# A change to a kernel

A Trainium2 kernel in raw Bass. Each change is traced through the code before it is run; then its result is given, and at the end why.

## The inputs

From the reference program:

~~~python
kernel_name = 'mk_xattn_ffn_d2_seqx_r8_a0d6be'
~~~

The reference program's inputs, by name, type and shape:

~~~text
x: float32 [32, 64, 256]
ctx_2048: float32 [32, 64, 256]
L0_xattn_W_q: float32 [64, 512]
L0_xattn_W_kv: float32 [64, 1024]
L0_xattn_W_out: float32 [512, 64]
L0_xattn_b_out: float32 [64]
L0_ffn_Wg: float32 [256, 8]
L0_ffn_W1: float32 [8, 256, 352]
L0_ffn_W3: float32 [8, 256, 352]
L0_ffn_W2: float32 [8, 352, 256]
L0_ffn_sw1: float32 [256, 352]
L0_ffn_sw3: float32 [256, 352]
L0_ffn_sw2: float32 [352, 256]
L1_xattn_wq: float32 [256, 2048]
L1_xattn_wk: float32 [256, 512]
L1_xattn_wv: float32 [256, 512]
L1_xattn_wo: float32 [2048, 256]
L1_xattn_wk_ctx: float32 [256, 512]
L1_xattn_wv_ctx: float32 [256, 512]
L1_xattn_q_norm_w: float32 [128]
L1_xattn_k_norm_w: float32 [128]
L1_ffn_gate_w: float32 [256, 8]
L1_ffn_w_gate: float32 [8, 256, 176]
L1_ffn_w_up: float32 [8, 256, 176]
L1_ffn_w_down: float32 [8, 176, 256]
~~~

## The kernel

This version passes the check below. Parts that the changes do not touch are left out, as marked.

~~~python
from contextlib import ExitStack
import numpy as np
# ... lines 3 to 8 stand in the diff
AX = mybir.AxisListType
P = 128
NB = 32
S = 64
D = 256
TILES = NB * S // P
LN_EPS = 1e-5
class Scope:
    def __init__(self, nc, ctx):
        self.nc, self.ctx = nc, ctx
    def sb(self, name, shape, dt=F32):
        return self.ctx.enter_context(self.nc.sbuf_tensor(name, shape, dt))
    def ps(self, name, shape, dt=F32):
        return self.ctx.enter_context(self.nc.psum_tensor(name, shape, dt))
    def sem(self, name):
        sem = self.ctx.enter_context(self.nc.semaphore(name))
        SPENT.append(sem)
        return sem
SPENT = []
def clear_spent(nc, live):
    with nc.Block() as block:
        @block.gpsimd
        def _(pool):
            for sem in SPENT:
                if not any(sem is other for other in live):
                    pool.sem_clear(sem)
    SPENT.clear()
def wait(eng, sem, value):
    if isinstance(value, int) and value <= 0:
        return
    eng.wait_ge(sem, value)
# ... lines 40 to 42 left out
    def exists(self, i, j):
        return not isinstance(i, int) or 0 <= self.body * i + j < self.steps
# ... lines 45 to 54 left out
        for j in range(self.body):
            step(turns - 1, j)
        for j in range(self.lag):
            step(turns + j // self.body, j % self.body)
H0 = 8
E0 = 64
def first_weights(nc, W_q, W_kv, W_out, b_out, x, x_all, x_loaded, ident, score_w, out_w, bias0):
    scale = float(E0) ** -0.5
    with ExitStack() as ctx:
        s = Scope(nc, ctx)
# ... lines 65 to 70 stand in the diff
        w_loaded = s.sem("w_loaded")
        zeroed = s.sem("zeroed")
        ident_ready = s.sem("ident_ready")
        turned = s.sem("turned")
        wT_ready = s.sem("wT_ready")
        products = s.sem("products")
        stored = s.sem("stored")
        with nc.Block() as block:
            @block.sync
            def _(sp):
                sp.dma_start(w_in[:, 0:512], W_q).then_inc(w_loaded, 16)
                sp.dma_start(w_in[:, 512:1536], W_kv).then_inc(w_loaded, 16)
                sp.dma_start(wo_in[:], W_out.rearrange("(p k) n -> k p n", k=P)).then_inc(w_loaded, 16)
                for b in range(2):
                    sp.dma_start(bias0[b * S:(b + 1) * S, :],
                                 b_out.rearrange("(d o) -> d o", o=1)).then_inc(w_loaded, 16)
                xt = x.rearrange("(t b) d n -> (b d) t n", b=2)
                for c in range(4):
                    sp.dma_start(x_all[:, 4 * c:4 * c + 4, :], xt[:, 4 * c:4 * c + 4, :]).then_inc(x_loaded, 16)
            @block.gpsimd
            def _(pool):
                nc.gpsimd.memset(ident[:], 0.0).then_inc(zeroed, 1)
# ... lines 93 to 99 stand in the diff
                pe.wait_ge(ident_ready, 1)
                for c in range(12):
                    last = nc.tensor.transpose(ps_t[:, c, :], w_in[:, c * P:(c + 1) * P], ident[0:E0, 0:E0])
                last.then_inc(turned, 1)
                pe.wait_ge(wT_ready, 1)
                for h in range(H0):
                    r, pair = E0 * (h % 2), h // 2
                    for b in range(2):
                        nc.tensor.matmul(ps_a[b * E0:(b + 1) * E0, h % 2, pair, :], wT[r:r + E0, pair, :],
                                         wT[r:r + E0, 4 + pair, :], start=True, stop=True)
                for h in range(H0):
                    r, pair = E0 * (h % 2), h // 2
                    last = nc.tensor.matmul(ps_b[r:r + E0, h % 2, pair, :], wT[r:r + E0, 8 + pair, :],
                                            wo_in[r:r + E0, pair, :], start=True, stop=True)
                last.then_inc(products, 1)
            @block.vector
            def _(dve):
# ... lines 117 to 128 stand in the diff
def rows_rstd_stage(nc, x_all, x_loaded, mean_var, rstd, label):
    with ExitStack() as ctx:
        s = Scope(nc, ctx)
        stats = s.sb(f"stats_{label}", [P, TILES, 6])
        std = s.sb(f"std_{label}", [P, TILES])
        stats_done = s.sem(f"stats_done_{label}")
        var_done = s.sem(f"var_done_{label}")
        eps_done = s.sem(f"eps_done_{label}")
        sqrt_done = s.sem(f"sqrt_done_{label}")
        rstd_done = s.sem(f"rstd_done_{label}")
# ... lines 139 to 146 left out
                    dve.wait_ge(stats_done, t + 1)
                    nc.vector.bn_aggr(mean_var[:, t, :], stats[:, t, :]).then_inc(var_done, 1)
                dve.wait_ge(var_done, TILES)
                nc.vector.tensor_scalar(std[:], mean_var[:, :, 1], LN_EPS, None, ALU.add).then_inc(eps_done, 1)
                dve.wait_ge(sqrt_done, 1)
                nc.vector.reciprocal(rstd[:], rstd[:]).then_inc(rstd_done, 1)
            @block.scalar
            def _(act):
                act.wait_ge(eps_done, 1)
                nc.scalar.activation(rstd[:], std[:], ACT.Sqrt).then_inc(sqrt_done, 1)
# ... lines 157 to 170 stand in the diff
        probs = s.sb("probs", [P, 4, 4, D])
        probs_T = room[:, 0:8, :].rearrange("p (u r k) n -> p u r k n", u=2, r=2)
# ... lines 173 to 184 stand in the diff
        scores_done = s.sem("scores_done")
        max_ready = s.sem("max_ready")
        exp_ready = s.sem("exp_ready")
        rden_ready = s.sem("rden_ready")
        probs_ready = s.sem("probs_ready")
        turned = s.sem("probs_turned")
        turned_a = s.sem("turned_copied_by_act")
        turned_d = s.sem("turned_copied_by_dve")
        pv_done = s.sem("pv_done")
        heads_ready = s.sem("heads_ready")
# ... lines 195 to 201 stand in the diff
            return 2 * i + j // UNITS
        with nc.Block() as block:
            @block.sync
            def _(sp):
# ... lines 206 to 213 stand in the diff
                with sp.Fori(1, TILES // 2) as i:
                    for k in range(2):
# ... lines 216 to 223 stand in the diff
                    nc.gpsimd.tensor_tensor(p3, p3, rden[:, j % 4, :].unsqueeze(2).to_broadcast([P, 4, D]),
                                            ALU.mult).then_inc(probs_ready, 1)
# ... lines 226 to 241 stand in the diff
                    pe.wait_ge(ctx_loaded[k], 48 * (i + (j // BODY0) + 1))
                    wait(pe, x_updated, 2 * (t - 1))
                    wait(pe, heads_ready, BODY0 * i + j - UNITS - 3)
                    for c in range(2):
                        last = nc.tensor.transpose(ps_o[:, 1, c * P:(c + 1) * P],
                                                   ctx_tile[:, k, c * P:(c + 1) * P], ident[:])
# ... lines 248 to 261 stand in the diff
                    pe.wait_ge(probs_ready, g + 1)
                    wait(pe, turned_a, g)
                    wait(pe, turned_d, g)
                    for r in range(2):
                        for kb in range(2):
                            for qb in range(2):
                                last = nc.tensor.transpose(ps_pT[:, r, kb, qb * P:(qb + 1) * P],
                                                           probs[:, j % 4, 2 * r + qb, kb * P:(kb + 1) * P], ident[:])
                    last.then_inc(turned, 1)
                def values(i, j):
                    g, k, b = BODY0 * i + j, j // UNITS % 2, j % 2
                    pe.wait_ge(turned_a, g + 1)
                    pe.wait_ge(turned_d, g + 1)
                    pe.wait_ge(ctxT_ready, tile_of(i, j) + 1)
                    wait(pe, heads_ready, g)
                    if (j - 1) % UNITS >= UNITS - 2:
                        wait(pe, x_updated, 2 * tile_of(i, j - 1) + (j - 1) % 2 + 1)
                    if j % UNITS == 2:
                        pe.wait_ge(ctxT_ready, turn.at_most(tile_of(i, j) + 2, TILES))
                    for kb in range(2):
                        for r in range(2):
                            last = nc.tensor.matmul(ps_o[r * E0:(r + 1) * E0, 0, :],
                                                    ctx_T[:, k, kb, b * E0:(b + 1) * E0],
# ... lines 285 to 287 left out
                def output(i, j):
                    t, b = tile_of(i, j), j % 2
                    pe.wait_ge(heads_ready, BODY0 * i + j + 1)
                    wait(pe, x_updated, 2 * t + b)
                    for pr in range(4):
                        last = nc.tensor.matmul(ps_o[b * E0:(b + 1) * E0, 1, :], out_w[:, pr, :],
                                                heads[:, b, pr, :], start=(pr == 0), stop=(pr == 3),
                                                skip_group_check=True)
                    last.then_inc(out_done, 1)
                def step(i, j):
                    if exists(i, j):
# ... lines 299 to 305 stand in the diff
                    if exists(i, j - 2):
                        turn_probs(i, j - 2)
                    if exists(i, j - 3):
# ... lines 309 to 315 stand in the diff
                def copy_context(i, j):
                    t = tile_of(i, j)
# ... lines 318 to 323 stand in the diff
                    wait(act, turned, g - 3)
                    for c in range(4):
                        last = nc.scalar.activation(probs[:, j % 4, c, :], ps_s[:, j % 2, c, :], ACT.Exp,
                                                    bias=neg_max[:, j % 4, c:c + 1], scale=1.0,
                                                    accum_out=den[:, j % 4, c:c + 1])
                    last.then_inc(exp_ready, 1)
                def copy_turned(i, j):
                    g = BODY0 * i + j
                    act.wait_ge(turned, g + 1)
                    wait(act, pv_done, g - 1)
                    nc.scalar.copy(probs_T[:, j % 2, 0], ps_pT[:, 0]).then_inc(turned_a, 1)
                def copy_heads(i, j):
                    t, b = tile_of(i, j), j % 2
                    act.wait_ge(pv_done, BODY0 * i + j + 1)
                    wait(act, out_done, 2 * (t - 1) + b + 1)
                    nc.scalar.copy(heads[:, b, j // 2 % 4, :], ps_o[:, 0, :]).then_inc(heads_ready, 1)
# ... lines 340 to 345 stand in the diff
                        copy_turned(i, j - 2)
# ... lines 347 to 366 stand in the diff
                    wait(dve, exp_ready, g - 3)
                    nc.vector.tensor_reduce(neg_max[:, j % 4, :], ps_s[:, j % 2], AX.X, ALU.max,
                                            negate=True).then_inc(max_ready, 1)
                def copy_turned(i, j):
                    g = BODY0 * i + j
                    dve.wait_ge(turned, g + 1)
                    wait(dve, pv_done, g - 1)
                    nc.vector.tensor_copy(probs_T[:, j % 2, 1], ps_pT[:, 1]).then_inc(turned_d, 1)
                def denominators(i, j):
                    g = BODY0 * i + j
                    dve.wait_ge(exp_ready, g + 1)
                    wait(dve, probs_ready, g - 3)
                    nc.vector.reciprocal(rden[:, j % 4, :], den[:, j % 4, :]).then_inc(rden_ready, 1)
                def update(i, j):
                    t, b = tile_of(i, j), j % 2
                    r = slice(b * S, (b + 1) * S)
                    dve.wait_ge(out_done, 2 * t + b + 1)
                    nc.vector.scalar_tensor_tensor(x_all[r, t, :], ps_o[r, 1, :], bias0[r, 0:1], x_all[r, t, :],
                                                   ALU.add, ALU.add).then_inc(x_updated, 1)
# ... lines 386 to 403 stand in the diff
CHUNKS0 = [(0, 128), (128, 128), (256, 96)]
CAP = NB * S // E
SLOTS = E * CAP
FAR = 2 * SLOTS
def load_first_experts(eng, W1, W3, W2, w13, w2, loaded):
    for k in range(2):
        rows = slice(k * P, (k + 1) * P)
        for h, w in enumerate((W1, W3)):
            eng.dma_start(w13[:, k, :, h * HID0:(h + 1) * HID0],
# ... lines 413 to 423 left out
def logits_stage(nc, label, x_all, mean_var, rstd, ident, gate_w, gate_loaded, xn_all, logits):
    with ExitStack() as ctx:
        s = Scope(nc, ctx)
        rows = s.sb(f"rows_{label}", [P, 2, D])
        xT = s.sb(f"xT_{label}", [P, 2, D])
        ps_x = s.ps(f"ps_x_{label}", [P, 2, 512])
        ps_l = s.ps(f"ps_l_{label}", [P, 512])
# ... lines 431 to 437 left out
        exists = turn.exists
        with nc.Block() as block:
            @block.vector
            def _(dve):
                def step(i, j):
                    if exists(i, j):
                        t = 2 * i + j
                        wait(dve, turned, t - 1)
                        nc.vector.tensor_scalar(rows[:, j, :], x_all[:, t, :], mean_var[:, t, 0:1],
                                                column(rstd, t), ALU.subtract, ALU.mult).then_inc(rows_ready, 1)
# ... lines 448 to 473 left out
            def _(act):
                def step(i, j):
                    if exists(i, j):
# ... lines 477 to 479 left out
                        nc.scalar.copy(xT[:, j, :], ps_x[:, j, 0:D]).then_inc(xT_ready, 1)
# ... lines 481 to 485 left out
        self.eng, self.sem, self.n = eng, sem, 0
# ... lines 487 to 490 left out
def pick_first(link, nc, from_eight, values, best, ranked, rank, one_hot):
    wide = lambda a: a.unsqueeze(2).to_broadcast([P, TILES, E])
    per_expert = from_eight[:].unsqueeze(1).to_broadcast([P, TILES, E])
    link(nc.vector.tensor_reduce(best[:], values[:], AX.X, ALU.max))
    link(nc.vector.tensor_tensor(ranked[:], values[:], wide(best[:]), ALU.is_equal))
    link(nc.vector.tensor_tensor(ranked[:], ranked[:], per_expert, ALU.mult))
    link(nc.vector.tensor_reduce(rank[:], ranked[:], AX.X, ALU.min))
    link(nc.vector.tensor_tensor(one_hot[:], per_expert, wide(rank[:]), ALU.is_equal))
def first_routing(nc, logits, scatter_at, gather_at, gate):
    with ExitStack() as ctx:
        s = Scope(nc, ctx)
        BF = mybir.dt.bfloat16
        wide = lambda a: a.unsqueeze(2).to_broadcast([P, TILES, E])
# ... lines 504 to 518 left out
        ps_c = s.ps("r_ps_c", [P, 512])
# ... lines 520 to 526 left out
        with nc.Block() as block:
# ... lines 528 to 538 left out
            def _(dve):
# ... lines 540 to 543 left out
                nc.vector.tensor_tensor(shifted[:], logits[:], wide(best[:]), ALU.subtract).then_inc(shift_ready, 1)
# ... lines 545 to 548 left out
                link(nc.vector.tensor_tensor(ranked[:], one_hot[:], ps_c[:, 0:TILES * E].rearrange("p (t e) -> p t e", e=E),
                                             ALU.mult))
                link(nc.vector.tensor_reduce(pos[:], ranked[:], AX.X, ALU.add))
                link(nc.vector.tensor_scalar(keep[:], pos[:], float(CAP), None, ALU.is_le))
                link(nc.vector.tensor_tensor(gate[:], gate[:], keep[:], ALU.mult))
                link(nc.vector.tensor_scalar(slot[:], rank[:], float(CAP), float(E * CAP - 1), ALU.mult, ALU.add))
                link(nc.vector.tensor_tensor(slot[:], slot[:], pos[:], ALU.add))
                link(nc.vector.tensor_tensor(idx[:, 0, :], slot[:], far[:], ALU.subtract))
                link(nc.vector.tensor_tensor(idx[:, 0, :], idx[:, 0, :], keep[:], ALU.mult))
                link(nc.vector.tensor_tensor(idx[:, 0, :], idx[:, 0, :], far[:], ALU.add))
                link(nc.vector.tensor_scalar(idx[:, 1, :], slot[:], float(-(SLOTS - 1)), None, ALU.add))
                link(nc.vector.tensor_tensor(idx[:, 1, :], idx[:, 1, :], keep[:], ALU.mult))
# ... lines 561 to 577 left out
def first_ffn(nc, label, ident, weights, weights_loaded, x_all=None, xn_all=None, table=None, results=None, extra_pool=None):
    w13_of, w2_of = weights
    with ExitStack() as ctx:
        s = Scope(nc, ctx)
        rows = s.sb(f"rows_{label}", [P, 2, D])
        xT = s.sb(f"xT_{label}", [P, 2, D])
        hid = s.sb(f"hid_{label}", [P, 2, HID0])
        hT = s.sb(f"hT_{label}", [P, 2, 3, P])
        y = s.sb(f"y_{label}", [P, 2, D])
        ps_x = s.ps(f"ps_x_{label}", [P, 512])
        ps_h = s.ps(f"ps_h_{label}", [P, 2, 2, 512])
        ps_hT = s.ps(f"ps_hT_{label}", [P, 512])
        ps_y = s.ps(f"ps_y_{label}", [P, 512])
# ... lines 591 to 600 left out
        stored = [s.sem(f"stored{k}_{label}") for k in range(2)]
        each = 16 if table is not None else 1
        turn = Turns(2, TILES, 4, 2)
        exists = turn.exists
        with nc.Block() as block:
# ... lines 606 to 608 left out
            def _(sp):
                if table is None:
                    return
                def step(i, j):
# ... lines 613 to 616 left out
                    if exists(i, j - 3):
                        n = 2 * i + j - 3
                        sp.wait_ge(y_used, n + 1)
                        sp.dma_start(results[n], y[:, (j - 3) % 2, :]).then_inc(stored[(j - 3) % 2], 16)
# ... lines 621 to 625 left out
                for k in range(2):
                    sp.wait_ge(stored[k], 16 * TILES // 2)
            @block.tensor
            def _(pe):
# ... lines 630 to 653 left out
                def down(i, j):
# ... lines 655 to 657 left out
                    for c, (r0, w) in enumerate(CHUNKS0):
                        last = nc.tensor.matmul(ps_y[:, 0:D], hT[0:w, m, c, :], w2_of(i + j // 2, c)[0:w, :],
# ... lines 660 to 673 left out
            def _(act):
                def step(i, j):
                    if exists(i, j):
# ... lines 677 to 679 left out
                        nc.scalar.copy(xT[:, j, :], ps_x[:, 0:D]).then_inc(xT_ready, 1)
                    if exists(i, j - 2):
# ... lines 682 to 685 left out
                        nc.scalar.copy(hT[0:w, j, 2, :], ps_hT[0:w, 2 * P:3 * P])
                        nc.scalar.copy(hT[:, j, 0:2, :], ps_hT[:, 0:2 * P].rearrange("p (c n) -> p c n", c=2)).then_inc(hT_ready, 1)
# ... lines 688 to 695 left out
            def _(dve):
                def step(i, j):
# ... lines 698 to 701 left out
                    if exists(i, j - 1):
                        n, m = 2 * i + j - 1, (j - 1) % 2
                        dve.wait_ge(silu_ready, n + 1)
                        nc.vector.tensor_tensor(hid[:, m, :], hid[:, m, :], ps_h[:, m, 1, 0:HID0], ALU.mult).then_inc(hid_ready, 1)
                    if exists(i, j - 2):
                        n = 2 * i + j - 2
                        dve.wait_ge(y_done, n + 1)
                        if table is None:
                            nc.vector.tensor_tensor(x_all[:, n, :], x_all[:, n, :], ps_y[:, 0:D], ALU.add).then_inc(y_used, 1)
                        else:
                            wait(dve, stored[j], 16 * (i - 1))
                            nc.vector.tensor_copy(y[:, j, :], ps_y[:, 0:D]).then_inc(y_used, 1)
                turn.run(dve, step)
def first_experts(nc, x_all, mean_var, rstd, ident, Wg, shared_weights, w13, w2, loaded, table, results, table_zeroed,
                  prefetch):
    with ExitStack() as ctx:
        s = Scope(nc, ctx)
        xn_all = s.sb("xn_all_f", [P, TILES, D])
# ... lines 720 to 725 left out
        s2 = s.sb("s2", [P, 3, D])
# ... lines 727 to 750 left out
        with nc.Block() as block:
# ... lines 752 to 758 left out
            def _(dve):
                for t in range(TILES):
                    dve.wait_ge(gathered[t], 16)
                    nc.vector.scalar_tensor_tensor(x_all[:, t, :], xn_all[:, t, :], gate[:, t:t + 1], x_all[:, t, :],
                                                   ALU.mult, ALU.add).then_inc(added, 1)
H1 = 16
GROUPS = 4
DH = 128
HG = H1 // GROUPS
KEYS = 2 * S
# ... lines 769 to 780 left out
def rope_stage(nc, rope, q_norm, k_norm, tables, mask):
    with ExitStack() as ctx:
# ... lines 783 to 789 left out
        with nc.Block() as block:
            @block.sync
            def _(sp):
                for b in range(2):
                    sp.dma_start(angle[b * S:(b + 1) * S], rope.rearrange("c s d -> s c d")).then_inc(angle_loaded, 16)
                for n, v in enumerate((q_norm, k_norm)):
                    sp.dma_start(w[:, n, :], v.rearrange("(o d) -> o d", o=1).to_broadcast([P, DH])).then_inc(angle_loaded, 16)
            @block.vector
            def _(dve):
                dve.wait_ge(angle_loaded, 64)
                half = DH // 2
                link = Chain(dve, steps)
                link(nc.vector.tensor_scalar(w[:, 0, :], w[:, 0, :], float(DH) ** -0.5, None, ALU.mult))
                for n in range(2):
                    link(nc.vector.tensor_tensor(tables[:, n, 0, :], w[:, n, :], angle[:, 0, :], ALU.mult))
                    for a in range(2):
                        o = 1 - a
                        link(nc.vector.tensor_tensor(tables[:, n, 1, a * half:(a + 1) * half], w[:, n, o * half:(o + 1) * half],
                                                     angle[:, 1, a * half:(a + 1) * half], ALU.mult))
                link(nc.vector.tensor_copy(tables[0:S, 1, 0, :], w[0:S, 1, :]))
                link(nc.vector.memset(tables[0:S, 1, 1, :], 0.0))
            @block.gpsimd
            def _(pool):
                nc.gpsimd.memset(mask[:], 0.0).then_inc(zeros, 1)
                pool.wait_ge(zeros, 1)
                for h in range(2):
                    own = mask[h * S:(h + 1) * S, :, S:KEYS]
                    nc.gpsimd.affine_select(out=own, in_=own, compare_op=ALU.is_ge, fill=MASKED, base=0,
                                            pattern=[[0, 4], [-1, S]], channel_multiplier=1).then_inc(masked, 1)
def second_attention(nc, ctx_in, x_all, mean_var, rstd, ident, q_w, kv_w, o_w, loaded, tables, mask, prefetch):
    with ExitStack() as ctx:
# ... lines 821 to 824 left out
        rows = s.sb("a_rows", [P, 2, 2, D])
# ... lines 826 to 834 left out
        qT = s.sb("a_qT", [P, 2, GROUPS, 2, HG, S])
# ... lines 836 to 840 left out
        heads = s.sb("a_heads", [P, 2, HG, 2, S])
        ps_p = [s.ps(f"a_ps_p{n}", [P, 512]) for n in range(2)]
        ps_r = s.ps("a_ps_r", [P, 512])
        ps_s = s.ps("a_ps_s", [P, 4, KEYS])
        ps_pT = s.ps("a_ps_pT", [P, 4, P])
        ps_o = s.ps("a_ps_o", [P, 2, HG, S])
        ps_y = s.ps("a_ps_y", [P, 512])
        ps_x = s.ps("a_ps_x", [P, 512])
        ident_cast = s.sem("ident_cast")
        ctx_loaded = [s.sem(f"a_ctx_loaded{k}") for k in range(2)]
        xn_ready = s.sem("a_xn_ready")
# ... lines 852 to 864 left out
        scores_done = s.sem("a_scores_done")
# ... lines 866 to 876 left out
        exists = turn.exists
        src_tile = ctx_in.rearrange("(t b) d n -> (b d) t n", b=2)
# ... lines 879 to 882 left out
        with nc.Block() as block:
            @block.sync
            def _(sp):
                for k in range(2):
                    sp.dma_start(rows[:, k, 1, :], src_tile[:, k, :]).then_inc(ctx_loaded[k], 16)
                prefetch(sp)
                with sp.Fori(1, TILES // 2) as i:
                    for k in range(2):
                        sp.wait_ge(rows_turned, 2 * i + k - 1)
                        sp.dma_start(rows[:, k, 1, :], src_tile[:, 2 * i + k, :]).then_inc(ctx_loaded[k], 16)
            @block.gpsimd
            def _(pool):
                nc.gpsimd.memset(eps[:], RMS_EPS)
                nc.gpsimd.tensor_copy(ident_b[:], ident[:]).then_inc(ident_cast, 1)
                def rope(i, j, n):
# ... lines 898 to 902 left out
                    nc.gpsimd.tensor_tensor(turned_cos[:, n], turned_cos[:, n],
                                            inv_rms[:, 2 * (j % 2) + n, :].unsqueeze(2).to_broadcast([P, HG, DH]),
                                            ALU.mult).then_inc(roped[n], 1)
                def normalise(i, j):
                    u, m = BODY1 * i + j, j % 2
                    pool.wait_ge(rden_ready, u + 1)
                    nc.gpsimd.tensor_tensor(probs[:, m], probs[:, m], rden[:, m, :].unsqueeze(2).to_broadcast([P, 4, KEYS]),
                                            ALU.mult).then_inc(probs_ready, 1)
# ... lines 911 to 919 left out
            def _(pe):
                def turn_rows(i, j):
                    t, k = 2 * i + j // GROUPS, j // GROUPS % 2
                    pe.wait_ge(xn_ready, t + 1)
                    pe.wait_ge(ctx_loaded[k], 16 * (i + j // BODY1 + 1))
# ... lines 925 to 930 left out
                def project(i, j, n):
# ... lines 932 to 937 left out
                    if j % GROUPS < 2:
                        kind = 2 * (j % GROUPS)
                        for part in range(2):
                            for c in range(2):
                                last = nc.tensor.matmul(ps_p[n][part * S:(part + 1) * S, :],
                                                        rowsT[:, k, 1 - part, c, n * S:(n + 1) * S],
                                                        kv_w[:, kind + part, c, :], start=(c == 0), stop=(c == 1),
# ... lines 945 to 958 left out
                def score(i, j):
# ... lines 960 to 963 left out
                    nc.tensor.matmul(ps_s[:].rearrange("p a b -> p (a b)"), ident_b[:], mask[:].rearrange("p a b -> p (a b)"),
                                     start=True, stop=False)
                    for b in range(2):
                        for m in range(2):
                            last = nc.tensor.matmul(ps_s[:, 2 * b + m, :],
                                                    qT[:, k, g, b, 2 * m:2 * m + 2, :].rearrange("p h s -> p (h s)"),
                                                    kT[:, k, b, g, :], start=False, stop=(b == 1 and m == 1))
                    last.then_inc(scores_done, 1)
# ... lines 972 to 989 left out
                def output(i, j):
# ... lines 991 to 994 left out
                    for h in range(HG):
                        last = nc.tensor.matmul(ps_y[:, 0:D], heads[:, j % 2, h].rearrange("p b s -> p (b s)"),
# ... lines 997 to 1023 left out
            def _(act):
                def copy_rows(i, j):
# ... lines 1026 to 1028 left out
                    nc.scalar.copy(rowsT[:, k].rearrange("p a c n -> p (a c n)"), ps_x[:]).then_inc(rowsT_ready, 1)
                def keep_values(i, j, n):
# ... lines 1031 to 1033 left out
                    nc.scalar.copy(v[:, k, n, :], ps_p[n][:]).then_inc(v_kept[n], 1)
# ... lines 1035 to 1039 left out
                def inverse(i, j, n):
                    r, c = rope_steps(i, j), 2 * (j % 2) + n
                    act.wait_ge(summed[n], r + 1)
                    nc.scalar.activation(log_sq[:, c, :], mean_sq[:, c, :], ACT.Ln, bias=eps[:, 0:1],
                                         scale=1.0 / DH).then_inc(log_done, 1)
                    act.wait_ge(log_done, 2 * r + n + 1)
                    wait(act, roped[n], r - 1)
                    nc.scalar.activation(inv_rms[:, c, :], log_sq[:, c, :], ACT.Exp, scale=-0.5).then_inc(inv_ready[n], 1)
                def keep_rope(i, j, n):
                    k, r = j // GROUPS % 2, rope_steps(i, j)
                    act.wait_ge(rope_turned[n], r + 1)
                    if j % GROUPS == 0:
                        nc.scalar.copy(kT[:, k, n].rearrange("p g n -> p (g n)"), ps_r[:]).then_inc(rope_kept[n], 1)
                    else:
                        g = 2 * (j % GROUPS - 2) + n
                        nc.scalar.copy(qT[:, k, g].rearrange("p b h s -> p h b s"),
                                       ps_r[:].rearrange("p (h b s) -> p h b s", h=HG, b=2)).then_inc(rope_kept[n], 1)
                def exponents(i, j):
# ... lines 1058 to 1060 left out
                    for a in range(4):
                        last = nc.scalar.activation(probs[:, m, a, :], ps_s[:, a, :], ACT.Exp, bias=neg_max[:, m, a:a + 1],
                                                    scale=1.0, accum_out=den[:, m, a:a + 1])
                    last.then_inc(exp_ready, 1)
                def keep_heads(i, j):
# ... lines 1066 to 1068 left out
                    nc.scalar.copy(heads[:, m].rearrange("p h b s -> p b h s"), ps_o[:]).then_inc(heads_ready, 1)
# ... lines 1070 to 1098 left out
            def _(dve):
                def normalise_rows(i, j):
                    t, k = 2 * i + j // GROUPS, j // GROUPS % 2
                    wait(dve, rows_turned, t - 1)
                    nc.vector.tensor_scalar(rows[:, k, 0, :], x_all[:, t, :], mean_var[:, t, 0:1], column(rstd, t),
                                            ALU.subtract, ALU.mult).then_inc(xn_ready, 1)
                def rotate(i, j, n):
                    r, c = rope_steps(i, j), 2 * (j % 2) + n
                    q_or_k = 1 if j % GROUPS == 0 else 0
                    half = DH // 2
# ... lines 1109 to 1113 left out
                    def table(which, lo, hi):
                        return tables[:, q_or_k, which, lo:hi].unsqueeze(1).to_broadcast([P, HG, hi - lo])
                    nc.vector.tensor_tensor(turned_cos[:, n], job, table(0, 0, DH), ALU.mult)
                    nc.vector.tensor_tensor(turned_sin[:, n, :, 0:half], job[:, :, half:DH], table(1, 0, half), ALU.mult)
                    nc.vector.tensor_tensor(turned_sin[:, n, :, half:DH], job[:, :, 0:half], table(1, half, DH),
                                            ALU.mult).then_inc(rotated[n], 1)
                def maxima(i, j):
                    u, m = BODY1 * i + j, j % 2
                    dve.wait_ge(scores_done, u + 1)
                    wait(dve, exp_ready, u - 1)
                    nc.vector.tensor_reduce(neg_max[:, m, :], ps_s[:], AX.X, ALU.max, negate=True).then_inc(max_ready, 1)
# ... lines 1125 to 1134 left out
                def update(i, j):
                    t = 2 * i + j // GROUPS
                    dve.wait_ge(out_done, BODY1 * i + j + 1)
                    nc.vector.tensor_tensor(x_all[:, t, :], x_all[:, t, :], ps_y[:, 0:D], ALU.add).then_inc(x_updated, 1)
# ... lines 1139 to 1167 left out
def second_routing(nc, logits, combine):
    with ExitStack() as ctx:
# ... lines 1170 to 1183 left out
        wide = lambda a: a.unsqueeze(2).to_broadcast([P, TILES, E])
        with nc.Block() as block:
# ... lines 1186 to 1190 left out
            def _(dve):
# ... lines 1192 to 1194 left out
                link(nc.vector.tensor_scalar(ranked[:], hot[0][:], -3e38, None, ALU.mult))
                link(nc.vector.tensor_tensor(rest[:], logits[:], ranked[:], ALU.add))
                pick_first(link, nc, from_eight, rest, best[1], ranked, rank, hot[1])
                nc.vector.tensor_tensor(ratio[:], best[1][:], best[0][:], ALU.subtract).then_inc(diff_ready, 1)
# ... lines 1199 to 1201 left out
                link(nc.vector.tensor_tensor(weight[1][:], weight[0][:], ratio[:], ALU.mult))
                link(nc.vector.tensor_tensor(hot[0][:], hot[0][:], wide(weight[0][:]), ALU.mult))
                link(nc.vector.tensor_tensor(hot[1][:], hot[1][:], wide(weight[1][:]), ALU.mult))
# ... lines 1205 to 1209 left out
def second_ffn(nc, x_all, xn_all, ident, w_gu, w_d, loaded, combine, out):
    with ExitStack() as ctx:
        s = Scope(nc, ctx)
        rows = s.sb("e_rows", [P, 2, D])
# ... lines 1214 to 1217 left out
        ps_h = [s.ps(f"e_ps_h{n}", [P, 512]) for n in range(4)]
        ps_t = [s.ps(f"e_ps_t{n}", [P, 4, P]) for n in range(2)]
        ps_x = s.ps("e_ps_x", [P, 512])
        ps_y = s.ps("e_ps_y", [P, 512])
# ... lines 1222 to 1231 left out
        stored = s.sem("e_stored")
        turn = Turns(BODY2, TILES * E, E + 3)
        exists = turn.exists
# ... lines 1235 to 1237 left out
        def tile_of(i, j):
            return 2 * i + j // E
        def groups_due(j):
            return [(n, j - at) for n, at in enumerate(turn_at) if (j - at) % E == 0]
        with nc.Block() as block:
            @block.sync
            def _(sp):
                for t in range(TILES):
                    sp.wait_ge(x_ready, t + 1)
                    sp.dma_start(out_tile[:, t, :], x_all[:, t, :]).then_inc(stored, 16)
                sp.wait_ge(stored, 16 * TILES)
            @block.tensor
            def _(pe):
                def turn_rows(i, j):
                    t, k = tile_of(i, j), j // E % 2
# ... lines 1253 to 1257 left out
                def hidden(i, j):
                    u, k = BODY2 * i + j, j // E
                    pe.wait_ge(xT_ready, tile_of(i, j) + 1)
# ... lines 1261 to 1265 left out
                def turn_group(i, j, n):
                    t, k = tile_of(i, j), j // E % 2
# ... lines 1268 to 1275 left out
                def down(i, j):
                    t, k = tile_of(i, j), j // E % 2
                    pe.wait_ge(hT_ready, 3 * t + 3)
                    wait(pe, x_ready, t)
                    for m in range(BLOCKS1):
                        last = nc.tensor.matmul(ps_y[:, 0:D], hT[:, k, m, :], w_d[:, m, :],
# ... lines 1282 to 1297 left out
            def _(act):
                def copy_rows(i, j):
                    t, k = tile_of(i, j), j // E % 2
                    act.wait_ge(rows_turned, t + 1)
                    wait(act, h_done, E * (t - 1))
                    nc.scalar.copy(xT[:, k].rearrange("p c n -> p (c n)"), ps_x[:, 0:D]).then_inc(xT_ready, 1)
# ... lines 1304 to 1308 left out
                def copy_group(i, j, n):
                    t, k = tile_of(i, j), j // E % 2
# ... lines 1311 to 1313 left out
                    nc.scalar.copy(hT[:, k, lo:hi, :], ps_t[(3 * (j // E) + n) % 2][:, 0:hi - lo, :]).then_inc(hT_ready, 1)
# ... lines 1315 to 1325 left out
            def _(dve):
                def stage_rows(i, j):
                    t = tile_of(i, j)
                    wait(dve, rows_turned, t - 1)
                    nc.vector.tensor_copy(rows[:, j // E % 2, :], xn_all[:, t, :]).then_inc(rows_ready, 1)
                def gated(i, j):
                    u, t, k, e = BODY2 * i + j, tile_of(i, j), j // E, j % E
# ... lines 1333 to 1336 left out
                    nc.vector.scalar_tensor_tensor(hid[:, k, e * HID1:(e + 1) * HID1], act_g[:, j % 4, :], w,
                                                   ps_h[j % 4][:, HID1:2 * HID1], ALU.mult, ALU.mult).then_inc(hid_ready, 1)
                def update(i, j):
                    t = tile_of(i, j)
                    dve.wait_ge(y_done, t + 1)
                    nc.vector.tensor_tensor(x_all[:, t, :], x_all[:, t, :], ps_y[:, 0:D], ALU.add).then_inc(x_ready, 1)
# ... lines 1343 to 1351 left out
def second_experts(nc, x_all, mean_var, rstd, ident, gate_w_in, w_gu, w_d, loaded, out):
    with ExitStack() as ctx:
        s = Scope(nc, ctx)
        xn_all = s.sb("xn_all_e", [P, TILES, D])
# ... lines 1356 to 1366 left out
def build(nc, a, out):
    SPENT.clear()
    table = nc.dram_tensor("expert_rows", [SLOTS, D], F32, kind="Internal").ap()
    results = nc.dram_tensor("expert_results", [SLOTS, D], F32, kind="Internal").ap()
    with ExitStack() as ctx:
        s = Scope(nc, ctx)
        x_all = s.sb("x_all", [P, TILES, D])
# ... lines 1374 to 1376 left out
        q_w = s.sb("q_w", [P, 2, H1 * DH])
        kv_w = s.sb("kv_w", [P, 4, 2, GROUPS * DH])
        o_w = s.sb("o_w", [P, H1, D])
        x_loaded = s.sem("x_loaded")
        second_loaded = s.sem("second_attention_loaded")
        with ExitStack() as first:
            f = Scope(nc, first)
            w13 = f.sb("w13", [P, 2, E, 2 * HID0])
            w2 = f.sb("w2", [P, 3, E, D])
            first_loaded = f.sem("first_experts_loaded")
# ... lines 1387 to 1393 stand in the diff
                zero_made = t.sem("zero_made")
                with nc.Block() as block:
                    @block.gpsimd
                    def _(pool):
                        nc.gpsimd.memset(zero[:], 0.0).then_inc(zero_made, 1)
                first_weights(nc, a["L0_xattn_W_q"], a["L0_xattn_W_kv"], a["L0_xattn_W_out"], a["L0_xattn_b_out"],
                              a["x"], x_all, x_loaded, ident, score_w, out_w, bias0)
                rows_rstd_stage(nc, x_all, x_loaded, mean_var, rstd, "a")
                def prefetch_experts(sp):
# ... lines 1403 to 1409 left out
                first_attention(nc, a["ctx_2048"], x_all, mean_var, rstd, ident, score_w, out_w, bias0, o_w,
# ... lines 1411 to 1418 left out
        w_d = s.sb("w_d", [P, BLOCKS1, D])
# ... lines 1420 to 1431 left out
def rope_angles():
    half = np.arange(0, DH, 2, dtype=np.float64) / DH
    angle = np.outer(np.arange(S, dtype=np.float64), 1.0 / 10000.0 ** half)
    cos, sin = np.cos(angle), np.sin(angle)
    return np.stack([np.concatenate([cos, cos], -1), np.concatenate([-sin, sin], -1)]).astype(np.float32)
def kernel(**inputs):
# ... lines 1438 to 1444 left out
    out = nc.dram_tensor("out", (NB, S, D), F32, kind="ExternalOutput").ap()
# ... lines 1446 to 1448 left out
~~~

## The check

Each version is built for the chip and then run in the instruction-level simulator with its race detector on. The run must end, and the outputs must be finite and agree with the reference within bounds. A version can fail by a data race, a semaphore race, a deadlock, NaN or inf, wrong values, a read of memory that it has not written, or a refusal by the build. The simulator fills memory that was never written with NaN and refuses most reads of bytes that still belong to an earlier tile.

## Change 1, to the kernel above

~~~diff
--- before.py
+++ after.py
@@ -3,6 +3,7 @@
 import concourse.bass as bass
 from concourse import mybir
 F32 = mybir.dt.float32
+F32R = mybir.dt.float32r
 I32 = mybir.dt.int32
 ALU = mybir.AluOpType
 ACT = mybir.ActivationFunctionType
@@ -65,6 +66,7 @@
         w_in = s.sb("w_in", [E0, 3 * H0 * E0])
         wo_in = s.sb("wo_in", [P, H0 // 2, E0])
         wT = s.sb("wT", [P, 12, E0])
+        a_w = s.sb("a_w", [P, H0 // 2, P])
         ps_t = s.ps("ps_t", [P, 16, E0])
         ps_a = s.ps("ps_a", [P, 2, 8, E0])
         ps_b = s.ps("ps_b", [P, 2, 8, E0])
@@ -93,7 +95,6 @@
                 pool.wait_ge(zeroed, 1)
                 nc.gpsimd.affine_select(out=ident[:], in_=ident[:], compare_op=ALU.not_equal, fill=1.0,
                                         base=0, pattern=[[-1, P]], channel_multiplier=1).then_inc(ident_ready, 1)
-                nc.gpsimd.memset(score_w[:], 0.0).then_inc(zeroed, 1)
             @block.tensor
             def _(pe):
                 pe.wait_ge(w_loaded, 80)
@@ -117,12 +118,13 @@
                 dve.wait_ge(turned, 1)
                 nc.vector.tensor_copy(wT[:], ps_t[:, 0:12, :]).then_inc(wT_ready, 1)
                 dve.wait_ge(products, 1)
-                dve.wait_ge(zeroed, 2)
-                for b in range(2):
-                    r = slice(b * E0, (b + 1) * E0)
-                    for odd in range(2):
-                        nc.vector.tensor_scalar(score_w[r, odd::2, r], ps_a[r, odd, 0:4, :], scale, None,
-                                                ALU.mult).then_inc(stored, 1)
+                for odd in range(2):
+                    nc.vector.tensor_scalar(a_w[:, :, odd * E0:(odd + 1) * E0], ps_a[:, odd, 0:4, :], scale, None,
+                                            ALU.mult).then_inc(stored, 1)
+                dve.wait_ge(stored, 2)
+                nc.vector.tensor_copy(score_w[:, :, 0, :], a_w[:]).then_inc(stored, 1)
+                dve.wait_ge(stored, 3)
+                nc.vector.tensor_tensor(score_w[:, :, 1, :], a_w[:], score_w[:, :, 0, :], ALU.subtract).then_inc(stored, 1)
                 for odd in range(2):
                     r = slice(odd * E0, (odd + 1) * E0)
                     nc.vector.tensor_copy(out_w[r, :, :], ps_b[r, odd, 0:4, :]).then_inc(stored, 1)
@@ -157,14 +159,17 @@
 UNITS = H0 // 2 * 2
 BODY0 = 2 * UNITS
 STEPS0 = TILES * UNITS
+X_AT, CTX_AT = 1, 4
 def first_attention(nc, ctx_in, x_all, mean_var, rstd, ident, score_w, out_w, bias0, room, prefetch):
     with ExitStack() as ctx:
         s = Scope(nc, ctx)
         ctx_tile = s.sb("ctx_tile", [P, 2, D])
-        ctx_pad = s.sb("ctx_pad", [P, 2, 2, D])
+        ctx_twice = s.sb("ctx_twice", [P, 2, 2, D])
+        ctx_split = s.sb("ctx_split", [P, 2, 2, 2, D], F32R)
         ctx_T = s.sb("ctx_T", [P, 2, 2, P])
         xn = s.sb("xn", [P, 2, D])
-        q_sb = s.sb("q_sb", [P, 2, 2, D])
+        x_split = s.sb("x_split", [P, 2, 2, D], F32R)
+        q_split = s.sb("q_split", [P, 2, 2, D], F32R)
         neg_max = s.sb("neg_max", [P, 4, 4])
         den = s.sb("den", [P, 4, 4])
         rden = s.sb("rden", [P, 4, 4])
@@ -173,12 +178,17 @@
         heads = room[:, 8:16, :].rearrange("p (b q) n -> p b q n", b=2)
         ps_s = s.ps("ps_s", [P, 2, 4, D])
         ps_pT = s.ps("ps_pT", [P, 2, 2, D])
-        ps_q = s.ps("ps_q", [P, 2, D])
+        ps_q = s.ps("ps_q", [P, D])
         ps_o = s.ps("ps_o", [P, 2, D])
         ctx_loaded = [s.sem(f"ctx_loaded{k}") for k in range(2)]
-        pads_zero = s.sem("pads_zero")
+        ctx_high = s.sem("ctx_high")
+        ctx_parted = s.sem("ctx_parted")
         xn_ready = s.sem("xn_ready")
+        x_high = s.sem("x_high")
+        x_parted = s.sem("x_parted")
         q_done = s.sem("q_done")
+        q_high_a = s.sem("q_high_by_act")
+        q_high_d = s.sem("q_high_by_dve")
         q_ready = s.sem("q_ready")
         ctxT_done = s.sem("ctxT_done")
         ctxT_ready = s.sem("ctxT_ready")
@@ -195,7 +205,7 @@
         out_done = s.sem("out_done")
         x_updated = s.sem("x_updated")
         src_tile = ctx_in.rearrange("(t b) d n -> (b d) t n", b=2)
-        src_batch = ctx_in.rearrange("(t b) d n -> b d t n", b=2)
+        src_batch = ctx_in.rearrange("(t b) d n -> d t b n", b=2)
         turn = Turns(BODY0, STEPS0, 4)
         exists = turn.exists
         def tile_of(i, j):
@@ -206,8 +216,8 @@
                 def load(t, k, i):
                     wait(sp, scores_done, UNITS * (t - 1))
                     sp.dma_start(ctx_tile[:, k, :], src_tile[:, t, :]).then_inc(ctx_loaded[k], 16)
-                    for b in range(2):
-                        sp.dma_start(ctx_pad[b * S:(b + 1) * S, k, b, :], src_batch[b, :, t, :]).then_inc(ctx_loaded[k], 16)
+                    for half in range(2):
+                        sp.dma_start(ctx_twice[half * S:(half + 1) * S, k], src_batch[:, t]).then_inc(ctx_loaded[k], 16)
                 for k in range(2):
                     load(k, k, 0)
                 prefetch(sp)
@@ -216,8 +226,23 @@
                         load(2 * i + k, k, i)
             @block.gpsimd
             def _(pool):
-                for b in range(2):
-                    nc.gpsimd.memset(ctx_pad[(1 - b) * S:(2 - b) * S, :, b, :], 0.0).then_inc(pads_zero, 1)
+                def part_rows(i, j, b):
+                    t, k = tile_of(i, j), j // UNITS % 2
+                    own, other = slice(b * S, (b + 1) * S), slice((1 - b) * S, (2 - b) * S)
+                    pool.wait_ge(xn_ready, t + 1)
+                    wait(pool, q_done, UNITS * (t - 1))
+                    nc.gpsimd.tensor_copy(x_split[own, k, b, :], xn[own, k, :]).then_inc(x_high, 1)
+                    pool.wait_ge(x_high, 2 * t + b + 1)
+                    nc.gpsimd.tensor_tensor(x_split[other, k, b, :], xn[own, k, :], x_split[own, k, b, :],
+                                            ALU.subtract).then_inc(x_parted, 1)
+                def part_context(i, j, b):
+                    t, k = tile_of(i, j), j // UNITS % 2
+                    pool.wait_ge(ctx_loaded[k], 48 * (i + j // BODY0 + 1))
+                    wait(pool, scores_done, UNITS * (t - 1))
+                    nc.gpsimd.tensor_copy(ctx_split[:, k, b, 0, :], ctx_twice[:, k, b, :]).then_inc(ctx_high, 1)
+                    pool.wait_ge(ctx_high, 2 * t + b + 1)
+                    nc.gpsimd.tensor_tensor(ctx_split[:, k, b, 1, :], ctx_twice[:, k, b, :], ctx_split[:, k, b, 0, :],
+                                            ALU.subtract).then_inc(ctx_parted, 1)
                 def normalise(i, j):
                     pool.wait_ge(rden_ready, BODY0 * i + j + 1)
                     p3 = probs[:, j % 4]
@@ -226,16 +251,23 @@
                 def step(i, j):
                     if exists(i, j):
                         normalise(i, j)
+                    for first, part in ((X_AT, part_rows), (CTX_AT, part_context)):
+                        b = j % UNITS - first
+                        if b in (0, 1) and exists(i, j + UNITS - j % UNITS):
+                            part(i, j + UNITS - j % UNITS, b)
+                for part in (part_rows, part_context):
+                    for b in range(2):
+                        part(0, 0, b)
                 turn.run(pool, step)
             @block.tensor
             def _(pe):
                 def project(i, j):
-                    t, pair = tile_of(i, j), BODY0 // 2 * i + j // 2
-                    pe.wait_ge(xn_ready, t + 1)
-                    wait(pe, q_ready, pair)
-                    for r in range(2):
-                        last = nc.tensor.matmul(ps_q[:, r, :], score_w[:, (j + r) % H0, :], xn[:, j // UNITS % 2, :],
-                                                start=True, stop=True)
+                    t, g, k, b = tile_of(i, j), BODY0 * i + j, j // UNITS % 2, j % 2
+                    pe.wait_ge(x_parted, 2 * t + b + 1)
+                    wait(pe, q_ready, 2 * g)
+                    for part in range(2):
+                        last = nc.tensor.matmul(ps_q[:], score_w[:, j // 2 % 4, part, :], x_split[:, k, b, :],
+                                                start=(part == 0), stop=(part == 1))
                     last.then_inc(q_done, 1)
                 def turn_context(i, j):
                     t, k = tile_of(i, j), j // UNITS % 2
@@ -248,14 +280,15 @@
                     last.then_inc(ctxT_done, 1)
                 def score(i, j):
                     g, k, b = BODY0 * i + j, j // UNITS, j % 2
-                    pe.wait_ge(q_ready, BODY0 // 2 * i + j // 2 + 1)
-                    pe.wait_ge(ctx_loaded[k], 48 * (i + 1))
+                    pe.wait_ge(q_ready, 2 * (g + 1))
+                    pe.wait_ge(ctx_parted, 2 * tile_of(i, j) + b + 1)
                     wait(pe, exp_ready, g - 1)
                     for r in range(2):
                         for qb in range(2):
-                            last = nc.tensor.matmul(ps_s[:, j % 2, 2 * r + qb, :],
-                                                    q_sb[:, j // 2 % 2, r, qb * P:(qb + 1) * P],
-                                                    ctx_pad[:, k, b, :], start=True, stop=True)
+                            for part in range(2):
+                                last = nc.tensor.matmul(ps_s[:, j % 2, 2 * r + qb, :],
+                                                        q_split[:, j % 2, r, qb * P:(qb + 1) * P],
+                                                        ctx_split[:, k, b, part, :], start=(part == 0), stop=(part == 1))
                     last.then_inc(scores_done, 1)
                 def turn_probs(i, j):
                     g = BODY0 * i + j
@@ -299,7 +332,7 @@
                         score(i, j)
                     if j % UNITS == 5 and exists(i, j + UNITS):
                         turn_context(i, j + UNITS)
-                    if j % 2 == 1 and exists(i, j + 1):
+                    if exists(i, j + 1):
                         project(i, j + 1)
                     if (j - 4) % UNITS >= UNITS - 2 and exists(i, j - 4):
                         output(i, j - 4)
@@ -309,7 +342,6 @@
                         values(i, j - 3)
                 turn_context(0, 0)
                 project(0, 0)
-                pe.wait_ge(pads_zero, 2)
                 turn.run(pe, step)
             @block.scalar
             def _(act):
@@ -318,6 +350,11 @@
                     act.wait_ge(ctxT_done, t + 1)
                     wait(act, pv_done, UNITS * (t - 1))
                     nc.scalar.copy(ctx_T[:, j // UNITS % 2].rearrange("p k c -> p (k c)"), ps_o[:, 1, :]).then_inc(ctxT_ready, 1)
+                def keep_q_high(i, j):
+                    g = BODY0 * i + j
+                    act.wait_ge(q_done, g + 1)
+                    wait(act, scores_done, g - 1)
+                    nc.scalar.copy(q_split[0:E0, j % 2, 0, :], ps_q[0:E0, :]).then_inc(q_high_a, 1)
                 def exponents(i, j):
                     g = BODY0 * i + j
                     act.wait_ge(max_ready, g + 1)
@@ -340,6 +377,8 @@
                 def step(i, j):
                     if j % UNITS == 5 and exists(i, j + UNITS):
                         copy_context(i, j + UNITS)
+                    if exists(i, j + 1):
+                        keep_q_high(i, j + 1)
                     if exists(i, j):
                         exponents(i, j)
                     if exists(i, j - 2):
@@ -347,20 +386,26 @@
                     if exists(i, j - 3):
                         copy_heads(i, j - 3)
                 copy_context(0, 0)
+                keep_q_high(0, 0)
                 turn.run(act, step)
             @block.vector
             def _(dve):
                 def normalise_rows(i, j):
                     t = tile_of(i, j)
-                    wait(dve, q_done, 4 * (t - 1))
+                    wait(dve, x_parted, 2 * (t - 1))
                     nc.vector.tensor_scalar(xn[:, j // UNITS % 2, :], x_all[:, t, :], mean_var[:, t, 0:1],
                                             rstd[:, t:t + 1] if isinstance(t, int) else rstd[:, bass.ds(t, 1)],
                                             ALU.subtract, ALU.mult).then_inc(xn_ready, 1)
-                def copy_q(i, j):
-                    pair = BODY0 // 2 * i + j // 2
-                    dve.wait_ge(q_done, pair + 1)
-                    wait(dve, scores_done, 2 * (pair - 1))
-                    nc.vector.tensor_copy(q_sb[:, j // 2 % 2], ps_q[:]).then_inc(q_ready, 1)
+                def part_q(i, j):
+                    g = BODY0 * i + j
+                    dve.wait_ge(q_high_a, g + 1)
+                    wait(dve, scores_done, g - 1)
+                    nc.vector.tensor_copy(q_split[E0:P, j % 2, 1, :], ps_q[E0:P, :]).then_inc(q_high_d, 1)
+                    nc.vector.tensor_tensor(q_split[E0:P, j % 2, 0, :], ps_q[0:E0, :], q_split[0:E0, j % 2, 0, :],
+                                            ALU.subtract).then_inc(q_ready, 1)
+                    dve.wait_ge(q_high_d, g + 1)
+                    nc.vector.tensor_tensor(q_split[0:E0, j % 2, 1, :], ps_q[E0:P, :], q_split[E0:P, j % 2, 1, :],
+                                            ALU.subtract).then_inc(q_ready, 1)
                 def maxima(i, j):
                     g = BODY0 * i + j
                     dve.wait_ge(scores_done, g + 1)
@@ -386,18 +431,18 @@
                 def step(i, j):
                     if exists(i, j):
                         maxima(i, j)
-                    if j % 2 == 1 and exists(i, j + 1):
-                        copy_q(i, j + 1)
+                    if exists(i, j + 1):
+                        part_q(i, j + 1)
                     if (j - 4) % UNITS >= UNITS - 2 and exists(i, j - 4):
                         update(i, j - 4)
-                    if j % UNITS == 3 and exists(i, j + UNITS):
+                    if j % UNITS == 0 and exists(i, j + UNITS):
                         normalise_rows(i, j + UNITS)
                     if exists(i, j - 2):
                         copy_turned(i, j - 2)
                     if exists(i, j):
                         denominators(i, j)
                 normalise_rows(0, 0)
-                copy_q(0, 0)
+                part_q(0, 0)
                 turn.run(dve, step)
 E = 8
 HID0 = 352
@@ -1387,7 +1432,7 @@
             table_zeroed = f.sem("table_zeroed")
             with ExitStack() as attention:
                 t = Scope(nc, attention)
-                score_w = t.sb("score_w", [P, H0, P])
+                score_w = t.sb("score_w", [P, H0 // 2, 2, P], F32R)
                 out_w = t.sb("out_w", [P, H0 // 2, E0])
                 bias0 = t.sb("bias0", [P, 1])
                 zero = t.sb("zero", [P, D])
~~~

### Trace

1. Hunks in order.
- `F32R` alias added.
- `a_w` [P,4,P] added.
- `memset(score_w)` and its `zeroed` increment removed.
- DVE builds `a_w`, then `score_w[:, :, 0/1, :]` high and low parts, chained on `stored` 2, 3; wait `zeroed>=2` removed.
- `X_AT, CTX_AT = 1, 4`; `ctx_twice`, and F32R `ctx_split`, `x_split`, `q_split` replace `ctx_pad`, `q_sb`.
- `ps_q` becomes [P,D]; semaphores `ctx_high`, `ctx_parted`, `x_high`, `x_parted`, `q_high_a`, `q_high_d` added, `pads_zero` removed.
- `src_batch` is "d t b n"; both batches load into both halves, still 48 per tile.
- Pool gains `part_rows`, `part_context`, in prologue and step.
- PE `project` runs every step, 2 accumulating matmuls; `score` 2 per output.
- ACT gains `keep_q_high`; DVE `part_q` replaces `copy_q`; `normalise_rows` moves to j%8==0 and waits `x_parted`.
- `score_w` is [P,4,2,P] F32R.

2. Values. `ps_a[b*64+e, odd, pair, f]` holds A of head 2·pair+odd, equal in both halves, so `a_w[b*64+e, pair, odd*64+f]` = scale·A. For batch b, `x_split[:, k, b]` holds x_hi on `own` and x_lo on `other`. Project contracts 128 rows: part 0 gives A_hi·(x_hi+x_lo), part 1 adds A_lo·(x_hi+x_lo). `ps_q[odd*64+f]` is q of head 2·pair+odd, pair `j // 2 % 4`, b = j%2, the indices that `values` and `copy_heads` use. `q_split[:, m, 0]` is hi/lo of the even head, `[:, m, 1]` lo/hi of the odd head. `ctx_split[:, k, b, part]` is the same in both halves, so each score is (q_hi+q_lo)(c_hi+c_lo). All parts are written before use, and no zero padding remains to need `pads_zero` or the removed memset. The arithmetic agrees with the old form.

3. `first_weights`. Can the copy read `a_w` early? Two `tensor_scalar` bring `stored` to 2, `wait_ge(stored, 2)` precedes the copy, `wait_ge(stored, 3)` the subtract. The total moves from 6 to 2+1+1+2 = 6. Ordered.

4. New operands and partition starts. In `part_rows`, `tensor_tensor(x_split[other...], xn[own...], x_split[own...])` has both inputs starting at `own` and only the output shifted by 64; no PSUM operand on the Pool engine. Does the subtract read what another Q7 core wrote? The Trainium skill, page "GPSIMD Engine Reference", warns that consecutive Pool instructions are no barrier; `pool.wait_ge(x_high, 2*t+b+1)` and `pool.wait_ge(ctx_high, 2*t+b+1)` close both cases. In `part_q` each `tensor_tensor` has one PSUM and one SBUF input with the same start (0 and 0, then 64 and 64). All F32R matmuls have both operands F32R, K=128, M=128, 256 fp32 output columns. DMAs write F32 tensors only, so no cast falls on SP. On F32R outputs from Pool, ACT and DVE the Trainium skill does not say.

5. `ps_q` and its bank. PSUM: `ps_s` 8 KiB, `ps_pT` 4 KiB, `ps_q` now 1 KiB, `ps_o` 2 KiB. Does `ps_o` share the bank of `ps_q`, or straddle two banks? If packed at byte 13312, `ps_o[:,0]` would sit in the bank of `ps_q`. The placement is the allocator's and is not printed; it stays an open risk. Among the readers: ACT reads `ps_q[0:64]` after `q_done>=g+1`; DVE starts only after `q_high_a>=g+1`, so the two never meet in the bank. Project g waits `q_ready>=2g`, both subtracts of g−1; the copy is covered since the second subtract waits `q_high_d`, and the ACT read through `q_high_a`. Closed.

6. `q_ready` counts. Two increments per step from DVE alone: g=0 gives 2, score 0 waits 2; g=5 gives 12, score 5 waits 12; g=127 gives 256. Slot j%2 of `q_split` was last read by score g−2, complete at `scores_done = g−1`, the wait on ACT and DVE. The ACT overwrite of `q_split[0:64, m, 0]` against the DVE read of g−2 is ordered through `q_done>=g+1`, since project g waited `q_ready>=2g`. The first subtract has no wait on the preceding copy, but it neither reads nor writes the copy's bytes.

7. `x_split` and `xn`. Tile t, slot k=t%2. Pool waits `xn_ready>=t+1` and `q_done>=8(t−1)`: for t=2, 8 projects of tile 0 done; for t=15, 112 covers tile 13. Project waits `x_parted>=2t+b+1`: t=0 needs 1, 2 from the prologue; t=15 needs 31, 32. Pool step j%8=1,2 gives b=0,1 for the next tile, in order, and `exists` stops at tile 15. DVE rewrites `xn` slot k after `x_parted>=2(t−1)`, both parts of tile t−2, whose copies were awaited through `x_high`. The counts agree at both ends.

8. Context. `part_context` at j=4 calls j'=8: t=2i+1, k=1, wait 48(i+1); at j=12, j'=16: t=2i+2, k=0, wait 48(i+2). Slot `ctx_split[:, k]` is rewritten after `scores_done>=8(t−1)`. Can the load of tile t overwrite `ctx_twice` while Pool reads tile t−2? SP waits `scores_done>=8(t−1)`; scores of tile t−2 waited `ctx_parted` up to 2(t−2)+2. For `ctx_tile`, `turn_context` of tile t−2 is an earlier PE instruction than those scores, and matmuls complete in program order per the Trainium skill, page "TensorE: Matmul & The Clock Gate". One tile in flight per semaphore, so 48·n is unambiguous.

9. Deadlock. ACT step j: `keep_q_high(j+1)` needs project j+1, issued after score j, which needs `exp_ready>=g−1` from ACT step j−2. DVE: `maxima(j)`, then `part_q(j+1)`. Project j+1 needs `q_ready>=2(g+1)` from DVE step j−1. PE step j later waits `probs_ready` for j−2: Pool step j−2 needs `denominators(j−2)`, and earlier Pool steps' parts. `part_rows` at step 1 needs `normalise_rows` for tile 1 from DVE step 0, after `part_q(1)`, which needs project 1 and `x_parted>=2` from the prologue. At step 8, `normalise_rows` for tile 2 waits `x_parted>=2`, met; Pool step 9 waits `q_done>=8`, met at PE step 6. `part_context` at step 12 needs load 2, released at `scores_done>=8`. Project 8 at PE step 7 needs Pool step 1; score 9 needs Pool step 5. `turn_context` at j=5 targets j+8, unchanged. Every wait points back; no cycle. Whether the sync block's `prefetch` delays the loads is in left-out lines and affects only time.

10. SBUF growth per partition: `ctx_split` +8192, `x_split` +4096, `q_split` 4096 for `q_sb` 4096, `ctx_twice` equal to `ctx_pad`, `score_w` equal, `a_w` +2048 in its own scope. Known residents: `x_all` 16384, `q_w` 16384, `kv_w` 16384, `o_w` 16384, `w13` 45056, `w2` 24576 = 135168; attention about 52 KiB with `probs` 16384, plus `score_w`, `out_w`, `zero`. The sum is near 190 KiB, below about 208 KiB; some allocations are left out.

11. Weighing. No certain fault appears in the printed lines. Open risks, first to last: a build refusal over F32R writes, the partition-shifted Pool write or space; bank sharing of the 1 KiB `ps_q` with `ps_o`. The riskiest new access is the ACT and DVE reading of `ps_q` against the next project, closed by `dve.wait_ge(q_high_a, g + 1)` and `wait(pe, q_ready, 2 * g)`. The forecast is a pass.

Verdict before the run: it passes the check (chance of passing: 62 in 100).

### Result

The version failed with a data race.

~~~text
RaceCondition: Serialization hazard (Pool instruction with Q7 core 0 reading SBUF partitions 64-79 then Pool instruction with Q7 core 4 reading SBUF partitions 64-79): the earlier instruction is Pool instruction #13 and engine Pool is only synchronized with Pool instructions through #12 when the current instruction issues; two Q7 cores both reading, or both writing, the same 16 SBUF partitions at the same time can corrupt data and hang the Pool engine (seen on trn2 hardware). Make the Pool engine wait for the earlier instruction's completion before it issues the current one.
Earlier instruction:
I-307 :  PL TensorTensor wait:S[x_high]>=2 out=[dt.float32r@x_split_set+256:[[1024, 64], [1, 256]]] in=[dt.float32@xn_set+32768:[[512, 64], [1, 256]], dt.float32r@x_split_set+65792:[[1024, 64], [1, 256]]] op=AluOpType.subtract  update:S[x_parted]++1
Current instruction:
I-309 :  PL TensorCopy wait:S[ctx_loaded0]>=48 out=[dt.float32r@ctx_split_set:[[2048, 128], [1, 256]]] in=[dt.float32@ctx_twice_set:[[1024, 128], [1, 256]]]  update:S[ctx_high]++1
~~~

## Trying a fix

I-307, Pool instruction #13, waits for `x_high` 2, so it is the subtract of `part_rows(0, 0, 1)`. Its inputs start at partition 64, and Q7 cores count from there: core 0 reads 64-79. I-309, the copy of `part_context(0, 0, 0)`, starts at 0, so core 4 reads 64-79. The `x_high` wait covers Pool only through #12. The `own`/`other` slices of `part_rows` set this off.

The same slip recurs in the loop. `normalise` covers all 128 partitions just before the `b = 1` copy reads and writes from 64, and again after either subtract, whose output for `b = 0` starts at 64. A repair can order Pool on both sides of the shifted work: a `probs_ready` wait before the copy, an `x_parted` wait after the subtract. Inside `part_rows` both cover prologue and loop.

~~~diff
--- before.py
+++ after.py
@@ -232,8 +232,10 @@
                     pool.wait_ge(xn_ready, t + 1)
                     wait(pool, q_done, UNITS * (t - 1))
+                    wait(pool, probs_ready, UNITS * (t - 1) + X_AT + b + 1)
                     nc.gpsimd.tensor_copy(x_split[own, k, b, :], xn[own, k, :]).then_inc(x_high, 1)
                     pool.wait_ge(x_high, 2 * t + b + 1)
                     nc.gpsimd.tensor_tensor(x_split[other, k, b, :], xn[own, k, :], x_split[own, k, b, :],
                                             ALU.subtract).then_inc(x_parted, 1)
+                    pool.wait_ge(x_parted, 2 * t + b + 1)
                 def part_context(i, j, b):
                     t, k = tile_of(i, j), j // UNITS % 2
~~~

For tile 1, `b = 1`, the new wait is 3, met by `normalise` of step 2, which Pool has already issued; for tile 0 the value is not positive and is skipped. The `x_parted` wait counts the subtract just issued. Both semaphores rise only on Pool, so no cycle arises. `part_context` and `normalise` start at partition 0 throughout. The hidden risk is a PSUM bank shared by the 1 KiB `ps_q` and `ps_o`, since the message came from the prologue. Chance of passing: 72 in 100.

The patched version passed the check.

The run confirms that the two waits close the fault in the simulator and that neither deadlocks; the patched version was not run on a chip. It cures the fault and keeps the whole change. Neither wait was tested alone. Some order is surplus: for `b = 0` the `probs_ready` wait precedes an unshifted copy, and in the prologue the first subtract needs no wait after it. Pool gives up overlap between its cores there.

## Why change 1 failed

The rule comes from the message: two Q7 cores must not both read, or both write, the same 16 partitions at once. Different tensors do not separate them. Before the change, Pool's `normalise` ran alone in the loop on all 128 partitions, so each core kept its own 16.

On trn2, such a meeting has been seen to corrupt data and hang the engine, as the message says; whether the cores meet depends on timing.

The trace in hindsight. Step 4 saw "only the output shifted by 64", then asked only "Does the subtract read what another Q7 core wrote?" and closed on `x_high` and `ctx_high`. Those waits stand before each subtract. The step assumed that nothing was needed after it, and that instructions on different tensors cannot conflict. No step listed Pool's order in the prologue: copy, subtract, copy, subtract, then the context copy. That list shows shifted instructions next to a 128-partition one, with no wait on `x_parted` between. Step 11 filed "the partition-shifted Pool write" under build refusal only, and wrongly named the reads of `ps_q` as the riskiest new access. Its "No certain fault appears in the printed lines" is false too: the reported pair, and the missing wait between its two instructions, stand in the printed Pool code. That pair met on its reads, which start at partition 64 and at 0, and not on the shifted write.

Step 10's "attention about 52 KiB" recounts to 43008 bytes (42 KiB) for the large printed tiles; with `score_w`, `out_w` and `zero` the sum is 184320 bytes, 180 KiB. As for the other open risks, the patched version keeps the F32R writes, the shifted Pool output and the 1 KiB `ps_q`, and it built and passed.

To carry over. When a change gives a GpSimd instruction an operand that starts at a different partition than its other operands or than its neighbours' operands, check the Pool instructions before and after it for a wait on completion, even where they touch other tensors and both only read.
